# A change to a kernel

A Trainium2 kernel in raw Bass. Each change is traced through the code before it is run; then its result is given, and at the end why.

## The inputs

The reference program's inputs, by name, type and shape:

~~~text
L0_attn_x: float32 [16, 256, 128]
L0_attn_x_r: float32 [1, 1, 128]
L0_attn_x_w: float32 [1, 1, 128]
L0_attn_x_k: float32 [1, 1, 128]
L0_attn_x_v: float32 [1, 1, 128]
L0_attn_x_a: float32 [1, 1, 128]
L0_attn_x_g: float32 [1, 1, 128]
L0_attn_W_r: float32 [128, 128]
L0_attn_W_w: float32 [128, 128]
L0_attn_W_k: float32 [128, 128]
L0_attn_W_v: float32 [128, 128]
L0_attn_W_a: float32 [128, 128]
L0_attn_W_g: float32 [128, 128]
L0_attn_W_out: float32 [128, 128]
L0_attn_b_out: float32 [128]
L0_attn_gn_w: float32 [128]
L0_attn_gn_b: float32 [128]
L0_ffn_Wg: float32 [4, 128, 4]
L0_ffn_bg: float32 [4, 4]
L0_ffn_W1: float32 [4, 128, 512]
L0_ffn_b1: float32 [4, 512]
L0_ffn_W2: float32 [4, 512, 128]
L0_ffn_b2: float32 [4, 128]
~~~

## The kernel

This version passes the check below. Parts that the changes do not touch are left out, as marked.

~~~python
import numpy as np
import concourse.bass as bass
from concourse import mybir
from contextlib import ExitStack
D = 128
SEQS, LEN = 16, 256
TOK = SEQS * LEN
E, F, R = 4, 512, 4
FT = F // D
BLK = 512
NB = TOK // BLK
TPB = BLK // D
RP = 32
RT = BLK // RP
TURNS = R * NB
STEPS = TURNS * E
PASSES = TURNS // 2
GRP, GW = 16, 8
LN_EPS = 1e-5
GN_EPS = 0.00064
RSQRT_SEED = float(0x5F3759DF)
WARM_UP = 40
SPLIT_PASSES = 3
TAIL_PASS = PASSES - 3
DMA = 16
SPLITS = 5
QUADS = 4
def batch_of(k):
    return k if k < NB else NB + (k - NB) // QUADS
WG_AT = (QUADS - 1) * RP
P_R, P_W, P_K, P_V, P_A, P_G = range(6)
assert PASSES == SEQS and BLK == 2 * LEN
def mixer_gated_experts(nc, x, proj_t, mixes, wout_t, chan_vecs, wg, bg, w1, b1, w2, b2, cw_scratch, out):
    f32 = mybir.dt.float32
    f32r = mybir.dt.float32r
    i32 = mybir.dt.int32
    ALU = mybir.AluOpType
    ACT = mybir.ActivationFunctionType
    AX = mybir.AxisListType
    with ExitStack() as ctx:
        def sb(name, shape, dt=f32):
            return ctx.enter_context(nc.sbuf_tensor(name, shape, dt))
        def bank(name):
            return ctx.enter_context(nc.psum_tensor(name, [128, 512], f32))
        def sem(name):
            return ctx.enter_context(nc.semaphore(name))
        xn_t = sb("xn_t", [128, SEQS, LEN + 1])
        cur = sb("cur", [128, TOK])
# ... lines 49 to 61 left out
        ident = sb("ident", [128, 128])
# ... lines 63 to 65 left out
        tmp = sb("tmp", [128, 2, BLK])
# ... lines 67 to 94 left out
        th, o, xr = (sb(n, [128, 2, BLK]) for n in ("th", "o", "xr"))
# ... lines 96 to 103 left out
        rb = bank("r_bank")
        pb = bank("p_bank")
# ... lines 106 to 115 left out
        edge_zeroed, summed = sem("edge_zeroed"), sem("summed")
        cur_split = sem("cur_split")
        up_done = sem("up_done")
        gelu_done = sem("gelu_done")
        g_hi_done = sem("g_hi_done")
        g_lo_done = sem("g_lo_done")
        down_done = sem("down_done")
        combined = sem("combined")
        r_full, r_empty = sem("r_full"), sem("r_empty")
        p_full, p_empty = sem("p_full"), sem("p_empty")
        lgd_ready, lgth_ready = sem("lgd_ready"), sem("lgth_ready")
        cw_ready, cw_saved = sem("cw_ready"), sem("cw_saved")
        cwb_ready = [sem(f"cwb_ready{q}") for q in range(2)]
        xm_ready = sem("xm_ready")
        m_ready, mn_ready, go_ready = sem("m_ready"), sem("mn_ready"), sem("go_ready")
        dve_step = sem("dve_step")
        th_ready, z_ready = sem("th_ready"), sem("z_ready")
        x_again = [sem(f"x_again{q}") for q in range(2)]
        stored = [sem(f"stored{q}") for q in range(2)]
        def as_f32(ap):
            return ap.bitcast(f32)
        def norm_scale(engine, off, tiles):
            for c in tiles:
                h, t = c // TPB, c % TPB
                ins = engine.tensor_scalar(xn_st[:, h, t * D:(t + 1) * D], cur[:, off + c * D:off + (c + 1) * D],
                                           mean[:, c:c + 1], rstd[:, c:c + 1], ALU.subtract, ALU.mult)
                if t == TPB - 1:
                    ins.then_inc(xn_ready, 1)
        GATEW, SMALL, MIXW = 2, 4, 2
        J_RW, J_AG, J_KV, J_MIXED, J_MN, J_S = range(6)
        JOBS = 6
        def norming(i):
            return i < SPLIT_PASSES
        def ending(i):
            return i >= TAIL_PASS
        def routed(i):
            return SPLIT_PASSES <= i <= TAIL_PASS and i % 2 == 1
# ... lines 153 to 167 left out
        R_BEFORE = 3
# ... lines 169 to 172 left out
        r_jobs[PASSES - 1, "end_7"] = R_BEFORE + len(r_jobs)
        def end_job(b):
            i = TAIL_PASS + b // 2
            if i < PASSES:
                return r_jobs[i, "end_odd" if b % 2 else "end_even"]
            return r_jobs[PASSES - 1, f"end_{b}"]
        def splits_at(i, t):
            if norming(i):
                return {3: (2 * i + 2,), 7: (2 * i + 3,)}.get(t, ())
            if i == SPLIT_PASSES:
                return {1: (2 * i + 2, 2 * i + 3), 3: (2 * i + 4, 2 * i + 5)}.get(t, ())
            if i <= TAIL_PASS:
                return {1: (2 * i + 4,), 3: (2 * i + 5,)}.get(t, ())
            return ()
        block = ctx.enter_context(nc.Block())
        @block.sync
        def _(sp):
            def load_x(c):
                sp.dma_start(cur[:, c * BLK:(c + 1) * BLK].rearrange("p (t d) -> p t d", t=TPB),
                             x[c * BLK:(c + 1) * BLK, :].rearrange("(t p) d -> p t d", p=128)).then_inc(x_loaded[c], DMA)
            load_x(0)
            load_x(1)
            for e in range(E):
                sp.dma_start(w1_raw[:, e, :], w1[e]).then_inc(w1_loaded[e], DMA)
            sp.dma_start(w2_raw, w2.rearrange("e (t p) h -> p (e t) h", p=128)).then_inc(w2_loaded, DMA)
            sp.dma_start(b1_c[:, :], b1).then_inc(small_loaded, DMA)
            sp.dma_start(vec[:, :], chan_vecs).then_inc(small_loaded, DMA)
            sp.dma_start(mix[:, :], mixes).then_inc(small_loaded, DMA)
            sp.dma_start(b2_c[:, :], b2).then_inc(small_loaded, DMA)
            sp.dma_start(wo_raw, wout_t).then_inc(mixw_loaded, DMA)
            sp.dma_start(proj_raw, proj_t.rearrange("d (k j) -> d k j", k=6)).then_inc(mixw_loaded, DMA)
            for c in range(2, NB):
                load_x(c)
            def spread_gates(k):
                q, n = k % 2, batch_of(k)
                row = RP * (k % QUADS if k >= NB else 0)
                sp.wait_ge(cw_ready, n + 1)
                if k >= 2:
                    sp.wait_ge(combined, 2 + E * (k - 1))
                sp.dma_start(cw_scratch[q].rearrange("p c -> (p c)").rearrange("(e t c) -> t e c", e=E, t=RT),
                             cw[row:row + RT, n % 2, :].rearrange("t (e c) -> t e c", e=E)).then_inc(cw_saved, DMA)
                sp.wait_ge(cw_saved, DMA * (k + 1))
                sp.dma_start(cw_b[:, q, :],
                             cw_scratch[q].rearrange("p c -> (p c)").partition_broadcast(128)).then_inc(cwb_ready[q], DMA)
            def load_x_again(b):
                if b >= 2:
                    sp.wait_ge(r_empty, end_job(b - 2) + 1)
                sp.dma_start(xr[:, b % 2, :].rearrange("p (t d) -> p t d", t=TPB),
                             x[b * BLK:(b + 1) * BLK, :].rearrange("(t p) d -> p t d", p=128)).then_inc(x_again[b % 2], DMA)
            def store(b):
                sp.wait_ge(r_empty, end_job(b) + 1)
                sp.dma_start(out[b * BLK:(b + 1) * BLK, :].rearrange("(t p) d -> p t d", p=128),
                             o[:, b % 2, :].rearrange("p (t d) -> p t d", t=TPB)).then_inc(stored[b % 2], DMA)
            spread_gates(0)
            for i in range(TAIL_PASS):
                spread_gates(2 * i + 1)
                spread_gates(2 * i + 2)
            for i in range(TAIL_PASS, PASSES):
                b = 2 * (i - TAIL_PASS)
                load_x_again(b)
                load_x_again(b + 1)
                spread_gates(2 * i + 1)
                store(b)
                if i < PASSES - 1:
                    spread_gates(2 * i + 2)
                else:
                    load_x_again(NB - 2)
                store(b + 1)
            load_x_again(NB - 1)
            store(NB - 2)
            store(NB - 1)
            for q in range(2):
                sp.wait_ge(stored[q], DMA * (NB // 2))
        @block.gpsimd
        def _(pool):
            pool.memset(ident[:, :], 0.0).then_inc(made, 1)
            pool.memset(ahead[:, :, :, :], 0.0).then_inc(made, 1)
            pool.wait_ge(made, 2)
            pool.affine_select(out=ident[:, :], in_=ident[:, :], compare_op=ALU.not_equal, fill=1.0,
                               base=0, pattern=[[-1, 128]], channel_multiplier=1).then_inc(made, 1)
            pool.memset(cw_e[:, :, :], 0.0).then_inc(gates_padded, 1)
            pool.memset(xn_t[:, :, 0:1], 0.0).then_inc(edge_zeroed, 1)
            for e in range(E):
                pool.wait_ge(hi_split, e + 1)
                nc.gpsimd.tensor_tensor(w1_lo[:, e, :], w1_raw[:, e, :], as_f32(w1_hi[:, e, :]),
                                        ALU.subtract).then_inc(lo_split, 1)
            for e in range(E):
                h = slice(e * FT, (e + 1) * FT)
                pool.wait_ge(hi_split, E + e + 1)
                nc.gpsimd.tensor_tensor(w2_lo[:, h, :], w2_raw[:, h, :], as_f32(w2_hi[:, h, :]),
                                        ALU.subtract).then_inc(lo_split, 1)
            pool.wait_ge(hi_split, 2 * E + 2)
            nc.gpsimd.tensor_tensor(wo_lo[:, :], wo_raw, as_f32(wo_hi[:, :]), ALU.subtract).then_inc(lo_split, 1)
            nc.gpsimd.tensor_tensor(pj_lo[:, :, :], proj_raw, as_f32(pj_hi[:, :, :]), ALU.subtract).then_inc(lo_split, 1)
            for i in range(PASSES):
                for t in range(8):
                    s = 8 * i + t
                    if norming(i) and (1 if i > 0 else 3) <= t <= 4:
                        pool.wait_ge(rstd_ready, i + 2)
                        if t >= 3:
                            pool.wait_ge(xn_ready, 2 * i + 3)
                        norm_scale(nc.gpsimd, (i + 1) * (2 * BLK), (2 * t - 2, 2 * t - 1))
                    pool.wait_ge(combined, s + 3)
                    if s > 0:
                        pool.wait_ge(summed, DMA * s)
                    pool.dma_start(cur[:, s // E % NB * BLK:(s // E % NB + 1) * BLK], tmp[:, t % 2, :],
                                   accum_op=ALU.add).then_inc(summed, DMA)
        @block.scalar
        def _(act):
            act.dma_start(wg_c[:, :, :], wg.rearrange("d (r e) -> d r e", r=R)).then_inc(gate_loaded, DMA)
            act.dma_start(bg_b[:, :], bg.partition_broadcast(128)).then_inc(gate_loaded, DMA)
            act.wait_ge(made, 3)
            nc.scalar.activation(th[:, 0, 0:1], ident[:, 0:1], ACT.Gelu_apprx_tanh)
            for e in range(E):
                act.wait_ge(w1_loaded[e], DMA)
                nc.scalar.activation(w1_hi[:, e, :], w1_raw[:, e, :], ACT.Copy).then_inc(hi_split, 1)
            def router_tanh(k):
                n, p = batch_of(k), slice(0, RP if k < NB else QUADS * RP)
                act.wait_ge(lgd_ready, n + 1)
                nc.scalar.activation(lg_th[p, :], lg_d[p, :], ACT.Tanh).then_inc(lgth_ready, 1)
            def hidden(s1, e, gb, first=None, between=None):
                if first is not None:
                    first()
                if s1 == 0:
                    act.wait_ge(lo_split, E)
                else:
                    act.wait_ge(down_done, s1)
                for half in range(2):
                    for ft in (2 * half, 2 * half + 1):
                        act.wait_ge(up_done, 4 * s1 + ft + 1)
                        nc.scalar.activation(g[:, gb, ft * BLK:(ft + 1) * BLK], hb[ft][:, :], ACT.Gelu_apprx_tanh,
                                             bias=b1_c[:, e * FT + ft:e * FT + ft + 1]).then_inc(gelu_done, 1)
                    act.wait_ge(gelu_done, 4 * s1 + 2 * half + 2)
                    h = slice(half * FT * BLK // 2, (half + 1) * FT * BLK // 2)
                    nc.scalar.activation(g_hi[:, gb, h], g[:, gb, h], ACT.Copy).then_inc(g_hi_done, 1)
                    if half == 0 and between is not None:
                        between()
            def one_pass(i):
                def take_rw():
                    act.wait_ge(p_full, JOBS * i + J_RW + 1)
                    nc.scalar.activation(rw[:, :, :], pb[:, :].rearrange("p (a t) -> p a t", a=2), ACT.Tanh,
                                         scale=0.5).then_inc(p_empty, 1)
                def take_ag():
                    act.wait_ge(p_full, JOBS * i + J_AG + 1)
                    nc.scalar.activation(ag[:, :, :], pb[:, :].rearrange("p (a t) -> p a t", a=2), ACT.Tanh,
                                         scale=0.5).then_inc(p_empty, 1)
                def take_kv():
                    act.wait_ge(p_full, JOBS * i + J_KV + 1)
                    nc.scalar.activation(kv[:, 0, :], pb[:, 0:LEN], ACT.Tanh)
                    nc.scalar.activation(kv[:, 1, :], pb[:, LEN:2 * LEN], ACT.Copy).then_inc(p_empty, 1)
                def take_s():
                    act.wait_ge(p_full, JOBS * i + J_S + 1)
                    nc.scalar.activation(xn_t[:, i, 1:LEN + 1], pb[:, 0:LEN],
                                         ACT.Identity, bias=vec[:, 2:3]).then_inc(p_empty, 1)
                first = {1: take_rw, 2: take_ag, 3: take_kv, 7: take_s}
                between = {}
                if i <= SPLIT_PASSES:
                    between[2] = lambda: router_tanh(2 * i + 1)
                if norming(i) or routed(i):
                    between[6] = lambda: router_tanh(2 * i + 2)
                if ending(i):
                    b = 2 * (i - TAIL_PASS)
                    between[0] = lambda: end_tanh(b)
                    between[4] = lambda: end_tanh(b + 1)
                if i == PASSES - 1:
                    between[6] = lambda: end_tanh(NB - 2)
                for t in range(8):
                    if i == PASSES - 1 and t == 7:
                        take_s()
                    else:
                        hidden(8 * i + t + 1, (t + 1) % 4, (t + 1) % 2, first.get(t), between.get(t))
            def end_tanh(b):
                act.wait_ge(summed, DMA * (STEPS - E * (NB - b - 1)))
                if b >= 2:
                    act.wait_ge(r_full, end_job(b - 2) + 1)
                nc.scalar.activation(th[:, b % 2, :], cur[:, b * BLK:(b + 1) * BLK], ACT.Tanh,
                                     scale=0.5).then_inc(th_ready, 1)
            act.wait_ge(w2_loaded, DMA)
            for e in range(E):
                h = slice(e * FT, (e + 1) * FT)
                nc.scalar.activation(w2_hi[:, h, :], w2_raw[:, h, :], ACT.Copy).then_inc(hi_split, 1)
            act.wait_ge(mixw_loaded, DMA * MIXW)
            nc.scalar.activation(wo_hi[:, :], wo_raw, ACT.Copy).then_inc(hi_split, 1)
            nc.scalar.activation(pj_hi[:, :, :], proj_raw, ACT.Copy).then_inc(hi_split, 1)
            router_tanh(0)
            act.wait_ge(small_loaded, DMA * SMALL)
            hidden(0, 0, 0)
            act.wait_ge(lo_split, 2 * E)
            for i in range(PASSES):
                one_pass(i)
            end_tanh(NB - 1)
        @block.vector
        def _(dve):
            class Own:
                n = 0
            def link(ins):
                Own.n += 1
                ins.then_inc(dve_step, 1)
                dve.wait_ge(dve_step, Own.n)
            def inverse_root(v, n, out):
                a, b, t = y0[:, 0:n], y1[:, 0:n], yt[:, 0:n]
                link(nc.vector.tensor_scalar(a.bitcast(i32), v.bitcast(i32), -0.5, RSQRT_SEED, ALU.mult, ALU.add))
                for target in (b, a, out):
                    link(nc.vector.tensor_tensor(t, a, a, ALU.mult))
                    link(nc.vector.scalar_tensor_tensor(out=t, in0=t, scalar=-0.5, in1=v, op0=ALU.mult, op1=ALU.mult))
                    last = nc.vector.scalar_tensor_tensor(out=target, in0=t, scalar=1.5, in1=a, op0=ALU.add, op1=ALU.mult)
                    if target is not out:
                        link(last)
                    a = target
                return last
            def norm_stats(off, loaded=None):
                for t in range(2 * TPB):
                    if loaded is not None and t % TPB == 0:
                        dve.wait_ge(loaded[t // TPB], DMA)
                    last = nc.vector.bn_stats(stats[:, t, :], cur[:, off + t * D:off + (t + 1) * D])
                link(last)
                mean_a, sq_a, mean_b, sq_b = (stats[:, :, n] for n in (1, 2, 4, 5))
                nc.vector.tensor_tensor(mean[:, :], mean_a, mean_b, ALU.add)
                link(nc.vector.tensor_tensor(mdif[:, :], mean_a, mean_b, ALU.subtract))
                nc.vector.tensor_scalar(mean[:, :], mean[:, :], 0.5, None, ALU.mult)
                nc.vector.tensor_tensor(veps[:, :], sq_a, sq_b, ALU.add)
                link(nc.vector.tensor_tensor(mdif[:, :], mdif[:, :], mdif[:, :], ALU.mult))
                link(nc.vector.tensor_scalar(veps[:, :], veps[:, :], 1.0 / D, LN_EPS, ALU.mult, ALU.add))
                link(nc.vector.scalar_tensor_tensor(out=veps[:, :], in0=mdif[:, :], scalar=0.25, in1=veps[:, :],
                                                    op0=ALU.mult, op1=ALU.add))
            def norm_root():
                inverse_root(veps[:, :], 2 * TPB, rstd[:, :]).then_inc(rstd_ready, 1)
            def store_block(seq, off, job):
                dve.wait_ge(r_full, job + 1)
                dve.wait_ge(edge_zeroed, 1)
                xb = xn_t[:, seq:seq + 2, 1:LEN + 1]
                nc.vector.tensor_scalar(xb, rb[:, :].rearrange("p (b t) -> p b t", b=2), 1.0, None,
                                        ALU.mult).then_inc(r_empty, 1)
                dve.wait_ge(r_empty, job + 1)
                link(nc.vector.tensor_scalar(cur[:, off:off + BLK].rearrange("p (b t) -> p b t", b=2), xb, 1.0, None,
                                             ALU.mult))
            def split_cur(k):
                off, q = k % NB * BLK, k % SPLITS
                if k >= NB:
                    dve.wait_ge(summed, DMA * E * (k - NB + 1))
                if k >= SPLITS:
                    dve.wait_ge(up_done, E * FT * (k - SPLITS + 1))
                if k == 0 or k % NB == QUADS - 1 and k > NB:
                    nc.vector.tensor_scalar(wg_pad[:, WG_AT:WG_AT + 2 * E], as_f32(wg_hl[:, k // NB, :]), 1.0, None,
                                            ALU.mult)
                nc.vector.tensor_scalar(cur_hi[:, q, :], cur[:, off:off + BLK], 1.0, None, ALU.mult).then_inc(cur_split, 1)
                dve.wait_ge(cur_split, 2 * k + 1)
                nc.vector.tensor_tensor(cur_lo[:, q, :], cur[:, off:off + BLK], as_f32(cur_hi[:, q, :]),
                                        ALU.subtract).then_inc(cur_split, 1)
            def router_scores(k, job):
# ... lines 423 to 426 left out
                dve.wait_ge(r_full, job + 1)
                nc.vector.transpose(lgt[p, :, :].rearrange("p t c -> p (t c)"), rb[p, :]).then_inc(r_empty, 1)
                dve.wait_ge(r_empty, job + 1)
                link(nc.vector.tensor_tensor(l3, lgt[p, :, 0:E], lgt[p, :, E:2 * E], ALU.add))
                link(nc.vector.tensor_tensor(l3, l3, bg3, ALU.add))
# ... lines 432 to 444 left out
                nc.vector.scalar_tensor_tensor(out=lg_d[p, :].rearrange("p (t e) -> p t e", e=E),
                                               in0=sel_sum[p, :].unsqueeze(2).to_broadcast([rows, RT, E]), scalar=-0.5,
                                               in1=l3, op0=ALU.mult, op1=ALU.add).then_inc(lgd_ready, 1)
            def router_gates(k):
                n, p = batch_of(k), slice(0, RP if k < NB else QUADS * RP)
                dve.wait_ge(lgth_ready, n + 1)
                link(nc.vector.scalar_tensor_tensor(out=cw_e[p, :, 0:RT].rearrange("p e t -> p t e"),
                                                    in0=lg_th[p, :].rearrange("p (t e) -> p t e", e=E), scalar=1.0,
                                                    in1=half_sel[p, :].rearrange("p (t e) -> p t e", e=E),
                                                    op0=ALU.add, op1=ALU.mult))
                if n >= 2:
                    dve.wait_ge(cw_saved, DMA * (n - 1 if n < NB + 2 else NB + QUADS * (n - 1 - NB)))
                nc.vector.transpose(cw[p, n % 2, :], cw_e[p, :, :].rearrange("p e t -> p (e t)")).then_inc(cw_ready, 1)
            def g_low_part(s1, gb):
                for half in range(2):
                    dve.wait_ge(g_hi_done, 2 * s1 + half + 1)
                    h = slice(half * FT * BLK // 2, (half + 1) * FT * BLK // 2)
                    nc.vector.tensor_tensor(g_lo[:, gb, h], g[:, gb, h], as_f32(g_hi[:, gb, h]),
                                            ALU.subtract).then_inc(g_lo_done, 1)
            def combine(i, t):
                s, q, e = 8 * i + t, t // 4, t % 4
                dve.wait_ge(down_done, s + 2)
                if e == 0:
                    dve.wait_ge(cwb_ready[q], DMA * (i + 1))
                if s >= 2:
                    dve.wait_ge(summed, DMA * (s - 1))
                nc.vector.scalar_tensor_tensor(out=tmp[:, t % 2, :], in0=yb[t % 2][:, :], scalar=b2_c[:, e:e + 1],
                                               in1=cw_b[:, q, e * BLK:(e + 1) * BLK],
                                               op0=ALU.add, op1=ALU.mult).then_inc(combined, 1)
            norm_stats(0, x_loaded)
            norm_root()
            dve.wait_ge(rstd_ready, 1)
            norm_scale(nc.vector, 0, range(2 * TPB))
            dve.wait_ge(gate_loaded, DMA * GATEW)
            nc.vector.tensor_scalar(wg_hl[:, :, 0:E], wg_c[:, :, :], 1.0, None, ALU.mult).then_inc(wg_split, 1)
            dve.wait_ge(wg_split, 1)
            nc.vector.tensor_tensor(wg_hl[:, :, E:2 * E], wg_c[:, :, :], as_f32(wg_hl[:, :, 0:E]),
                                    ALU.subtract).then_inc(wg_split, 1)
            dve.wait_ge(wg_split, 2)
            dve.wait_ge(r_full, 1)
            nc.vector.tensor_scalar(cur[:, 0:BLK], rb[:, :], 1.0, None, ALU.mult).then_inc(r_empty, 1)
            dve.wait_ge(r_empty, 1)
            split_cur(0)
            dve.wait_ge(edge_zeroed, 1)
            nc.vector.tensor_scalar(xn_t[:, 0:2, 1:LEN + 1], cur[:, 0:BLK].rearrange("p (b t) -> p b t", b=2), 1.0,
# ... lines 490 to 495 left out
            nc.vector.tensor_scalar(gnw4[:, :], vec[:, 0:1], 0.25, None, ALU.mult)
            nc.vector.tensor_scalar(gnb2[:, :], vec[:, 1:2], 0.5, None, ALU.mult).then_inc(combined, 2)
            g_low_part(0, 0)
            store_block(2, BLK, 2)
# ... lines 500 to 504 left out
            def mixer_input(i, job, kinds):
                xs = xn_t[:, i, :]
                if job == 0:
                    link(nc.vector.tensor_tensor(xx[:, :], xs[:, 0:LEN], xs[:, 1:LEN + 1], ALU.subtract))
                else:
                    dve.wait_ge(xm_ready, 6 * i + 2 * job)
                for n, k in enumerate(kinds):
                    last = nc.vector.scalar_tensor_tensor(out=xm[:, n, :], in0=xx[:, :], scalar=mix[:, k:k + 1],
                                                          in1=xs[:, 1:LEN + 1], op0=ALU.mult, op1=ALU.add)
                link(last)
                b = job % 2
                if job == 2:
                    dve.wait_ge(p_full, JOBS * i + J_RW + 1)
                nc.vector.tensor_scalar(xm_hi[:, b, :, :], xm[:, :, :], 1.0, None, ALU.mult).then_inc(xm_ready, 1)
                dve.wait_ge(xm_ready, 6 * i + 2 * job + 1)
                nc.vector.tensor_tensor(xm_lo[:, b, :, :], xm[:, :, :], as_f32(xm_hi[:, b, :, :]),
                                        ALU.subtract).then_inc(xm_ready, 1)
            def mixer_scan(i):
                dve.wait_ge(p_empty, JOBS * i + J_KV + 1)
                nc.vector.tensor_scalar(dec[:, :], rw[:, 1, :], -0.5, 0.5, ALU.mult, ALU.add)
                link(nc.vector.scalar_tensor_tensor(out=uk[:, :], in0=ag[:, 0, :], scalar=1.0, in1=kv[:, 0, :],
                                                    op0=ALU.add, op1=ALU.mult))
                link(nc.vector.scalar_tensor_tensor(out=u[:, :], in0=uk[:, :], scalar=0.5, in1=kv[:, 1, :],
                                                    op0=ALU.mult, op1=ALU.mult))
                link(nc.vector.tensor_tensor_scan(st[:, :], dec[:, :], u[:, :], 0.0, ALU.mult, ALU.add))
                nc.vector.scalar_tensor_tensor(out=mixed[:, :], in0=rw[:, 0, :], scalar=1.0, in1=st[:, :],
                                               op0=ALU.add, op1=ALU.mult).then_inc(m_ready, 1)
            def mixer_norm(i):
                dve.wait_ge(p_full, JOBS * i + J_MIXED + 1)
                m3 = pb[:, 0:2 * D].rearrange("p (g c) -> p g c", c=GW)
                link(nc.vector.tensor_reduce(gsum[:, :], m3, AX.X, ALU.add))
                nc.vector.scalar_tensor_tensor(out=cen[:, :].rearrange("p (g c) -> p g c", c=GW),
                                               in0=gsum[:, :].unsqueeze(2).to_broadcast([128, 2 * GRP, GW]),
                                               scalar=-1.0 / GW, in1=m3, op0=ALU.mult, op1=ALU.add).then_inc(p_empty, 1)
                dve.wait_ge(p_empty, JOBS * i + J_MIXED + 1)
                link(nc.vector.tensor_tensor(sq[:, :], cen[:, :], cen[:, :], ALU.mult))
                link(nc.vector.tensor_reduce(gvar[:, :], sq[:, :].rearrange("p (g c) -> p g c", c=GW), AX.X, ALU.add))
                link(nc.vector.tensor_scalar(gvar[:, :], gvar[:, :], 1.0 / (4 * GW), GN_EPS, ALU.mult, ALU.add))
                link(inverse_root(gvar[:, :], 2 * GRP, rt[:, :]))
                nc.vector.tensor_tensor(mn[:, :].rearrange("p (g c) -> p g c", c=GW),
                                        cen[:, :].rearrange("p (g c) -> p g c", c=GW),
                                        rt[:, :].unsqueeze(2).to_broadcast([128, 2 * GRP, GW]),
                                        ALU.mult).then_inc(mn_ready, 1)
            def mixer_gate(i):
                dve.wait_ge(p_full, JOBS * i + J_MN + 1)
                nc.vector.tensor_scalar(gn[:, :], pb[:, 0:LEN], gnw4[:, :], gnb2[:, :], ALU.mult,
                                        ALU.add).then_inc(p_empty, 1)
                dve.wait_ge(p_empty, JOBS * i + J_MN + 1)
                link(nc.vector.scalar_tensor_tensor(out=gated[:, :], in0=ag[:, 1, :], scalar=1.0, in1=gn[:, :],
                                                    op0=ALU.add, op1=ALU.mult))
                nc.vector.tensor_scalar(go_hi[:, :], gated[:, :], 1.0, None, ALU.mult).then_inc(go_ready, 1)
                dve.wait_ge(go_ready, 2 * i + 1)
                nc.vector.tensor_tensor(go_lo[:, :], gated[:, :], as_f32(go_hi[:, :]), ALU.subtract).then_inc(go_ready, 1)
            def end_product(b):
                q = b % 2
                dve.wait_ge(th_ready, b + 1)
                link(nc.vector.scalar_tensor_tensor(out=th[:, q, :], in0=th[:, q, :], scalar=1.0,
                                                    in1=cur[:, b * BLK:(b + 1) * BLK], op0=ALU.add, op1=ALU.mult))
                nc.vector.scalar_tensor_tensor(out=z[:, q, :].rearrange("p (b t) -> p b t", b=2),
                                               in0=th[:, q, :].rearrange("p (b t) -> p b t", b=2), scalar=0.5,
                                               in1=xn_t[:, 2 * b:2 * b + 2, 1:LEN + 1], op0=ALU.mult,
                                               op1=ALU.mult).then_inc(z_ready, 1)
            def end_output(b, job):
                q = b % 2
                dve.wait_ge(r_full, job + 1)
                dve.wait_ge(x_again[q], DMA * (b // 2 + 1))
                if b >= 2:
                    dve.wait_ge(stored[q], DMA * (b // 2))
                nc.vector.tensor_tensor(o[:, q, :], rb[:, :], xr[:, q, :], ALU.add).then_inc(r_empty, 1)
            def one_pass(i):
                b = 2 * (i - TAIL_PASS)
                for t in range(8):
                    s = 8 * i + t
                    if t == 0:
                        mixer_input(i, 0, (P_R, P_W))
                        if i == 0:
                            norm_stats(2 * BLK)
                        elif norming(i):
                            norm_root()
                    elif t == 1:
                        mixer_input(i, 1, (P_A, P_G))
                        if ending(i):
                            end_product(b)
                    elif t == 2:
                        mixer_input(i, 2, (P_K, P_V))
                        if i == 0:
                            norm_root()
                            dve.wait_ge(rstd_ready, 2)
                            norm_scale(nc.vector, 2 * BLK, range(TPB))
                    elif t == 3:
                        if ending(i):
                            end_output(b, r_jobs[i, "end_even"])
                        mixer_scan(i)
                        if norming(i):
                            store_block(4 * i + 4, i * (2 * BLK) + 2 * BLK, r_jobs[i, "norm_even"])
                    elif t == 4:
                        mixer_norm(i)
                    elif t == 5:
                        if ending(i):
                            end_product(b + 1)
                    elif t == 6:
                        mixer_gate(i)
                        if i + 1 < SPLIT_PASSES:
                            dve.wait_ge(xn_ready, 2 * i + 4)
                            norm_stats((i + 2) * (2 * BLK))
                    elif t == 7:
                        if norming(i):
                            store_block(4 * i + 6, i * (2 * BLK) + 3 * BLK, r_jobs[i, "norm_odd"])
                        if ending(i):
                            end_output(b + 1, r_jobs[i, "end_odd"])
                        if i == PASSES - 1:
                            end_product(NB - 2)
                    for k in splits_at(i, t):
                        split_cur(k)
                    if s + 1 < STEPS:
                        g_low_part(s + 1, (t + 1) % 2)
                    if t == 1 and i <= SPLIT_PASSES:
                        router_scores(2 * i + 1, r_jobs[i, "logits_odd"])
                    elif t == 2 and i <= SPLIT_PASSES:
                        router_gates(2 * i + 1)
                    elif t == 5 and norming(i):
                        router_scores(2 * i + 2, r_jobs[i, "logits_even"])
                    elif t == 5 and routed(i):
                        router_scores(2 * i + 2, r_jobs[i, "logits_four"])
                    elif t == 6 and (norming(i) or routed(i)):
                        router_gates(2 * i + 2)
                    combine(i, t)
            for i in range(PASSES):
                one_pass(i)
            end_output(NB - 2, end_job(NB - 2))
            dve.wait_ge(p_empty, JOBS * PASSES)
            end_product(NB - 1)
            end_output(NB - 1, end_job(NB - 1))
        @block.tensor
        def _(pe):
            def mm3(out_ap, w_hi, w_lo, v_hi, v_lo, start=True, stop=True):
                nc.tensor.matmul(out_ap, w_hi, v_lo, start=start, stop=False)
                nc.tensor.matmul(out_ap, w_lo, v_hi, start=False, stop=False)
                return nc.tensor.matmul(out_ap, w_hi, v_hi, start=False, stop=stop)
            def turn(job, src, tiles, ready, count, first=False):
                pe.wait_ge(ready, count)
                if not first:
                    pe.wait_ge(r_empty, job)
                for t in range(tiles):
                    ins = nc.tensor.transpose(rb[:, t * D:(t + 1) * D], src[:, t * D:(t + 1) * D], ident[:, :])
                    if first and t == 0:
                        ins.then_inc(down_done, 1)
                ins.then_inc(r_full, 1)
            def turn_mixer(i, job, src, ready):
                pe.wait_ge(ready, i + 1)
                pe.wait_ge(p_empty, JOBS * i + job)
                for t in range(2):
                    ins = nc.tensor.transpose(pb[:, t * D:(t + 1) * D], src[:, t * D:(t + 1) * D], ident[:, :])
                ins.then_inc(p_full, 1)
            def up(s1, e, q, split):
                first = s1 == 0
                if split is not None:
                    pe.wait_ge(cur_split, split)
                for ft in range(FT):
                    if not first:
                        pe.wait_ge(gelu_done, 4 * s1 + ft - 3)
                    w = slice(ft * D, (ft + 1) * D)
                    mm3(hb[ft][:, :], w1_hi[:, e, w], w1_lo[:, e, w], cur_hi[:, q, :], cur_lo[:, q, :]).then_inc(up_done, 1)
            def down(s, e, b):
                pe.wait_ge(combined, s + 1)
                for ft in range(FT):
                    if ft % 2 == 0:
                        pe.wait_ge(g_hi_done, 2 * s + ft // 2 + 1)
                    hi = g_hi[:, b, ft * BLK:(ft + 1) * BLK]
                    nc.tensor.matmul(yb[b][:, :], w2_hi[:, e * FT + ft, :], hi, start=(ft == 0), stop=False)
                    nc.tensor.matmul(yb[b][:, :], w2_lo[:, e * FT + ft, :], hi, start=False, stop=False)
                for ft in range(FT):
                    if ft % 2 == 0:
                        pe.wait_ge(g_lo_done, 2 * s + ft // 2 + 1)
                    last = nc.tensor.matmul(yb[b][:, :], w2_hi[:, e * FT + ft, :], g_lo[:, b, ft * BLK:(ft + 1) * BLK],
                                            start=False, stop=(ft == FT - 1))
                last.then_inc(down_done, 1)
            def logits_one(k, job):
                pe.wait_ge(cur_split, 2 * (k + 1))
                pe.wait_ge(r_empty, job)
                w = wg_pad[:, WG_AT:WG_AT + 2 * E]
                nc.tensor.matmul(rb[0:2 * E, :], w, cur_lo[:, k % SPLITS, :], start=True, stop=False)
                nc.tensor.matmul(rb[0:2 * E, :], w, cur_hi[:, k % SPLITS, :], start=False, stop=True).then_inc(r_full, 1)
            def logits_four(k, job):
                pe.wait_ge(r_empty, job)
                for n in range(QUADS):
                    pe.wait_ge(cur_split, 2 * (k + n + 1))
                    w = wg_pad[:, WG_AT - RP * n:WG_AT - RP * n + 128]
                    q = (k + n) % SPLITS
                    nc.tensor.matmul(rb[:, :], w, cur_lo[:, q, :], start=(n == 0), stop=False)
                    last = nc.tensor.matmul(rb[:, :], w, cur_hi[:, q, :], start=False, stop=(n == QUADS - 1))
                last.then_inc(r_full, 1)
            def project(i, job, kinds):
                pe.wait_ge(xm_ready, 6 * i + 2 * job + 2)
                if job > 0:
                    pe.wait_ge(p_empty, JOBS * i + job)
                for n, k in enumerate(kinds):
                    last = mm3(pb[:, n * LEN:(n + 1) * LEN], pj_hi[:, k, :], pj_lo[:, k, :],
                               xm_hi[:, job % 2, n, :], xm_lo[:, job % 2, n, :])
                last.then_inc(p_full, 1)
            def one_pass(i):
                b = 2 * (i - TAIL_PASS)
                for t in range(8):
                    s1 = 8 * i + t + 1
                    if s1 < STEPS:
                        k = s1 // E
                        up(s1, s1 % E, k % SPLITS, 2 * (k + 1) if s1 % E == 0 else None)
                    if norming(i) and t == 3:
                        turn(r_jobs[i, "norm_even"], xn_st[:, 0, :], TPB, xn_ready, 2 * i + 3)
                    if norming(i) and t == 7:
                        turn(r_jobs[i, "norm_odd"], xn_st[:, 1, :], TPB, xn_ready, 2 * i + 4)
                    down(8 * i + t, t % 4, t % 2)
                    if t == 0:
                        if i <= SPLIT_PASSES:
                            logits_one(2 * i + 1, r_jobs[i, "logits_odd"])
                        project(i, 0, (P_R, P_W))
                    elif t == 1:
                        project(i, 1, (P_A, P_G))
                    elif t == 2:
                        project(i, 2, (P_K, P_V))
                        if ending(i):
                            turn(r_jobs[i, "end_even"], z[:, 0, :], TPB, z_ready, b + 1)
                    elif t == 3:
                        turn_mixer(i, J_MIXED, mixed, m_ready)
                    elif t == 4 and norming(i):
                        logits_one(2 * i + 2, r_jobs[i, "logits_even"])
                    elif t == 4 and routed(i):
                        logits_four(2 * i + 2, r_jobs[i, "logits_four"])
                    elif t == 5:
                        turn_mixer(i, J_MN, mn, mn_ready)
                    elif t == 6:
                        pe.wait_ge(go_ready, 2 * i + 2)
                        pe.wait_ge(p_empty, JOBS * i + J_S)
                        mm3(pb[:, 0:LEN], wo_hi[:, :], wo_lo[:, :], go_hi[:, :], go_lo[:, :]).then_inc(p_full, 1)
                        if ending(i):
                            turn(r_jobs[i, "end_odd"], z[:, 1, :], TPB, z_ready, b + 2)
                    elif t == 7 and i == PASSES - 1:
                        turn(r_jobs[i, "end_6"], z[:, 0, :], TPB, z_ready, NB - 1)
            pe.wait_ge(made, 3)
            for _ in range(WARM_UP):
                nc.tensor.transpose(pb[:, 0:D], ident[:, :], ident[:, :])
            turn(0, xn_st[:, 0, :], TPB, xn_ready, 1, first=True)
            logits_one(0, 1)
            pe.wait_ge(lo_split, 1)
            up(0, 0, 0, 2)
            turn(2, xn_st[:, 1, :], TPB, xn_ready, 2)
            pe.wait_ge(lo_split, 2 * E + 2)
            for i in range(PASSES):
                one_pass(i)
            turn(end_job(NB - 1), z[:, 1, :], TPB, z_ready, NB)
def kernel(**inputs):
    import concourse.bacc as _bacc
    from concourse.bass_utils import run_bass_kernel_spmd as _run
    a = {k: np.asarray(v) for k, v in inputs.items()}
    kinds = "rwkvag"
    host = {
        "x": a["L0_attn_x"].reshape(TOK, D),
        "proj_t": np.concatenate([a[f"L0_attn_W_{k}"].T for k in kinds], axis=1),
        "mixes": np.stack([a[f"L0_attn_x_{k}"].reshape(D) for k in kinds], axis=1),
        "wout_t": a["L0_attn_W_out"].T,
        "chan_vecs": np.stack([a["L0_attn_gn_w"], a["L0_attn_gn_b"], a["L0_attn_b_out"]], axis=1),
        "wg": a["L0_ffn_Wg"].transpose(1, 0, 2).reshape(D, R * E),
        "bg": a["L0_ffn_bg"].reshape(R * E),
        "w1": a["L0_ffn_W1"],
        "b1": a["L0_ffn_b1"].reshape(E * FT, D).T,
        "w2": a["L0_ffn_W2"],
        "b2": a["L0_ffn_b2"].T,
    }
    nc = _bacc.Bacc("TRN2", target_bir_lowering=False, num_devices=1)
    arrays, args = {}, []
    for name, v in host.items():
        v = np.ascontiguousarray(v)
        arrays[f"in_{name}"] = v
        args.append(nc.dram_tensor(f"in_{name}", v.shape, mybir.dt.from_np(v.dtype), kind="ExternalInput").ap())
    scratch = nc.dram_tensor("cw_scratch", (2, RP, RT * E), mybir.dt.float32, kind="Internal").ap()
    out = nc.dram_tensor("out_0", (TOK, D), mybir.dt.float32, kind="ExternalOutput").ap()
    mixer_gated_experts(nc, *args, scratch, out)
    r = _run(nc, [arrays], core_ids=[0])
    return r.results[0]["out_0"].reshape(SEQS, LEN, D)
~~~

## The check

Each version is built for the chip and then run in the instruction-level simulator with its race detector on. The run must end, and the outputs must be finite and agree with the reference within bounds. A version can fail by a data race, a semaphore race, a deadlock, NaN or inf, wrong values, a read of memory that it has not written, or a refusal by the build. The simulator fills memory that was never written with NaN and refuses most reads of bytes that still belong to an earlier tile. The race detector takes semaphore waits and drains, with what follows from them, as order. Queue order serves between TensorE's matmuls and transposes, except in the row-tile case below; on another engine it does not order a compute instruction's write after an earlier compute instruction's read, whatever the distance. It also counts as data races, when nothing orders them, two engines on one PSUM bank and 32-partition quadrant, reads included; two matmuls from different row tiles of one tiling mode into one bank and quadrant; and two Pool instructions in which different Q7 cores both read or both write the same 16 partitions, the cores being counted from each operand's start partition. A wait on an engine's compute instruction covers its earlier compute instructions. Most reads of SBUF or PSUM bytes last written under another tensor's name are refused, padding included.

## Change 1, to the kernel above

~~~diff
--- before.py
+++ after.py
@@ -22,6 +22,7 @@
 WARM_UP = 40
 SPLIT_PASSES = 3
 TAIL_PASS = PASSES - 3
+ADDED_BY_DVE = 2
 DMA = 16
 SPLITS = 5
 QUADS = 4
@@ -130,6 +131,9 @@
         m_ready, mn_ready, go_ready = sem("m_ready"), sem("mn_ready"), sem("go_ready")
         dve_step = sem("dve_step")
         th_ready, z_ready = sem("th_ready"), sem("z_ready")
+        added, scaled = sem("added"), sem("scaled")
+        half_turned, half_done = sem("half_turned"), sem("half_done")
+        last_stored = sem("last_stored")
         x_again = [sem(f"x_again{q}") for q in range(2)]
         stored = [sem(f"stored{q}") for q in range(2)]
         def as_f32(ap):
@@ -240,9 +244,12 @@
                 store(b + 1)
             load_x_again(NB - 1)
             store(NB - 2)
-            store(NB - 1)
-            for q in range(2):
-                sp.wait_ge(stored[q], DMA * (NB // 2))
+            sp.wait_ge(half_done, 1)
+            sp.dma_start(out[(NB - 1) * BLK:(NB - 1) * BLK + BLK // 2, :].rearrange("(t p) d -> p t d", p=128),
+                         o[:, 1, 0:BLK // 2].rearrange("p (t d) -> p t d", t=TPB // 2)).then_inc(last_stored, DMA)
+            sp.wait_ge(stored[0], DMA * (NB // 2))
+            sp.wait_ge(stored[1], DMA * (NB // 2 - 1))
+            sp.wait_ge(last_stored, 2 * DMA)
         @block.gpsimd
         def _(pool):
             pool.memset(ident[:, :], 0.0).then_inc(made, 1)
@@ -272,6 +279,8 @@
                         if t >= 3:
                             pool.wait_ge(xn_ready, 2 * i + 3)
                         norm_scale(nc.gpsimd, (i + 1) * (2 * BLK), (2 * t - 2, 2 * t - 1))
+                    if s >= STEPS - ADDED_BY_DVE:
+                        continue
                     pool.wait_ge(combined, s + 3)
                     if s > 0:
                         pool.wait_ge(summed, DMA * s)
@@ -342,7 +351,10 @@
                     else:
                         hidden(8 * i + t + 1, (t + 1) % 4, (t + 1) % 2, first.get(t), between.get(t))
             def end_tanh(b):
-                act.wait_ge(summed, DMA * (STEPS - E * (NB - b - 1)))
+                if b == NB - 1:
+                    act.wait_ge(added, ADDED_BY_DVE)
+                else:
+                    act.wait_ge(summed, DMA * (STEPS - E * (NB - b - 1)))
                 if b >= 2:
                     act.wait_ge(r_full, end_job(b - 2) + 1)
                 nc.scalar.activation(th[:, b % 2, :], cur[:, b * BLK:(b + 1) * BLK], ACT.Tanh,
@@ -361,6 +373,9 @@
             for i in range(PASSES):
                 one_pass(i)
             end_tanh(NB - 1)
+            act.wait_ge(half_done, 2)
+            act.dma_start(out[(NB - 1) * BLK + BLK // 2:NB * BLK, :].rearrange("(t p) d -> p t d", p=128),
+                          o[:, 1, BLK // 2:BLK].rearrange("p (t d) -> p t d", t=TPB // 2)).then_inc(last_stored, DMA)
         @block.vector
         def _(dve):
             class Own:
@@ -471,6 +486,13 @@
                 nc.vector.scalar_tensor_tensor(out=tmp[:, t % 2, :], in0=yb[t % 2][:, :], scalar=b2_c[:, e:e + 1],
                                                in1=cw_b[:, q, e * BLK:(e + 1) * BLK],
                                                op0=ALU.add, op1=ALU.mult).then_inc(combined, 1)
+                if s >= STEPS - ADDED_BY_DVE:
+                    last = cur[:, s // E % NB * BLK:(s // E % NB + 1) * BLK]
+                    dve.wait_ge(summed, DMA * (STEPS - ADDED_BY_DVE))
+                    dve.wait_ge(combined, s + 3)
+                    if s > STEPS - ADDED_BY_DVE:
+                        dve.wait_ge(added, s - STEPS + ADDED_BY_DVE)
+                    nc.vector.tensor_tensor(last, last, tmp[:, t % 2, :], ALU.add).then_inc(added, 1)
             norm_stats(0, x_loaded)
             norm_root()
             dve.wait_ge(rstd_ready, 1)
@@ -555,14 +577,22 @@
                 nc.vector.tensor_scalar(go_hi[:, :], gated[:, :], 1.0, None, ALU.mult).then_inc(go_ready, 1)
                 dve.wait_ge(go_ready, 2 * i + 1)
                 nc.vector.tensor_tensor(go_lo[:, :], gated[:, :], as_f32(go_hi[:, :]), ALU.subtract).then_inc(go_ready, 1)
+            def end_scaled(b):
+                sx = xn_t[:, 2 * b:2 * b + 2, 1:LEN + 1]
+                if b == NB - 1:
+                    dve.wait_ge(p_empty, JOBS * PASSES)
+                    dve.wait_ge(added, ADDED_BY_DVE)
+                else:
+                    dve.wait_ge(summed, DMA * (STEPS - E * (NB - b - 1)))
+                nc.vector.scalar_tensor_tensor(out=sx, in0=cur[:, b * BLK:(b + 1) * BLK].rearrange("p (b t) -> p b t", b=2),
+                                               scalar=0.5, in1=sx, op0=ALU.mult, op1=ALU.mult).then_inc(scaled, 1)
             def end_product(b):
                 q = b % 2
                 dve.wait_ge(th_ready, b + 1)
-                link(nc.vector.scalar_tensor_tensor(out=th[:, q, :], in0=th[:, q, :], scalar=1.0,
-                                                    in1=cur[:, b * BLK:(b + 1) * BLK], op0=ALU.add, op1=ALU.mult))
+                dve.wait_ge(scaled, b + 1)
                 nc.vector.scalar_tensor_tensor(out=z[:, q, :].rearrange("p (b t) -> p b t", b=2),
-                                               in0=th[:, q, :].rearrange("p (b t) -> p b t", b=2), scalar=0.5,
-                                               in1=xn_t[:, 2 * b:2 * b + 2, 1:LEN + 1], op0=ALU.mult,
+                                               in0=th[:, q, :].rearrange("p (b t) -> p b t", b=2), scalar=1.0,
+                                               in1=xn_t[:, 2 * b:2 * b + 2, 1:LEN + 1], op0=ALU.add,
                                                op1=ALU.mult).then_inc(z_ready, 1)
             def end_output(b, job):
                 q = b % 2
@@ -584,6 +614,7 @@
                     elif t == 1:
                         mixer_input(i, 1, (P_A, P_G))
                         if ending(i):
+                            end_scaled(b)
                             end_product(b)
                     elif t == 2:
                         mixer_input(i, 2, (P_K, P_V))
@@ -601,6 +632,7 @@
                         mixer_norm(i)
                     elif t == 5:
                         if ending(i):
+                            end_scaled(b + 1)
                             end_product(b + 1)
                     elif t == 6:
                         mixer_gate(i)
@@ -613,7 +645,7 @@
                         if ending(i):
                             end_output(b + 1, r_jobs[i, "end_odd"])
                         if i == PASSES - 1:
-                            end_product(NB - 2)
+                            end_scaled(NB - 2)
                     for k in splits_at(i, t):
                         split_cur(k)
                     if s + 1 < STEPS:
@@ -631,10 +663,17 @@
                     combine(i, t)
             for i in range(PASSES):
                 one_pass(i)
+            end_product(NB - 2)
+            end_scaled(NB - 1)
+            end_product(NB - 1)
             end_output(NB - 2, end_job(NB - 2))
-            dve.wait_ge(p_empty, JOBS * PASSES)
-            end_product(NB - 1)
-            end_output(NB - 1, end_job(NB - 1))
+            dve.wait_ge(x_again[(NB - 1) % 2], DMA * (NB // 2))
+            dve.wait_ge(stored[(NB - 1) % 2], DMA * (NB // 2 - 1))
+            for n in range(2):
+                h = slice(n * BLK // 2, (n + 1) * BLK // 2)
+                dve.wait_ge(half_turned, n + 1)
+                nc.vector.tensor_tensor(o[:, (NB - 1) % 2, h], (rb, pb)[n][:, 0:BLK // 2], xr[:, (NB - 1) % 2, h],
+                                        ALU.add).then_inc(half_done, 1)
         @block.tensor
         def _(pe):
             def mm3(out_ap, w_hi, w_lo, v_hi, v_lo, start=True, stop=True):
@@ -751,7 +790,14 @@
             pe.wait_ge(lo_split, 2 * E + 2)
             for i in range(PASSES):
                 one_pass(i)
-            turn(end_job(NB - 1), z[:, 1, :], TPB, z_ready, NB)
+            pe.wait_ge(z_ready, NB)
+            pe.wait_ge(r_empty, end_job(NB - 1))
+            pe.wait_ge(p_empty, JOBS * PASSES)
+            for t in range(TPB):
+                ins = nc.tensor.transpose((rb, pb)[t // 2][:, t % 2 * D:(t % 2 + 1) * D], z[:, 1, t * D:(t + 1) * D],
+                                          ident[:, :])
+                if t % 2 == 1:
+                    ins.then_inc(half_turned, 1)
 def kernel(**inputs):
     import concourse.bacc as _bacc
     from concourse.bass_utils import run_bass_kernel_spmd as _run
~~~

### Trace

1. Hunks in order.
- `ADDED_BY_DVE = 2`; new semaphores `added`, `scaled`, `half_turned`, `half_done`, `last_stored`.
- SP: `store(7)` becomes a half store of `o[:,1,0:256]` after `half_done>=1`; new final waits.
- Pool: the accumulate DMAs for s = 126, 127 are skipped.
- ACT `end_tanh(7)` waits on `added`; ACT stores `o[:,1,256:512]`.
- DVE `combine`: adds `tmp` into `cur` block 7 for s = 126, 127.
- `end_scaled` writes `xn_t[:,2b:2b+2,1:]` in place; `end_product` loses its write of `th` and read of `cur`.
- `end_product(6)` moves out of pass 15; tail reordered; block 7 output in halves from `rb`, `pb`.
- PE: last turn split over `rb` and `pb`.

2. Numbers: NB = 8, TURNS = 32, STEPS = 128, PASSES = 16, TAIL_PASS = 13. Tail passes 13, 14, 15 have b = 0, 2, 4. Steps 124 to 127 hit block `s//4 % 8 = 7`.

3. `summed` now tops out at 126·16 = 2016. Remaining waits: `combine` needs 16(s−1) ≤ 2016 at s = 127; `end_tanh(6)` and `end_scaled(6)` need 16·(128−4) = 1984; `split_cur` at most k = 31, 16·4·24 = 1536; the new wait 16·126 = 2016. All reachable. Pool still waits `summed >= DMA*s` before issuing, so one DMA is in flight at a time and multiples of 16 are unambiguous.

4. DVE adds. `combined` starts with 2, so combine s brings it to s+3; the wait `combined >= s+3` covers the write of `tmp[:,t%2]`. s = 126: `summed >= 2016` covers DMAs 124, 125 into block 7. s = 127: `added >= 1` orders it after the add at 126. Overwrite of `tmp[:,1]` at 127: last reader is DMA 125, covered by `summed >= 16·126`. Both inputs in SBUF from partition 0, out equal to in0: legal.

5. `end_scaled(b)` reads of `cur`: block b is final after step 96+4b+3, i.e. `summed >= 16(100+4b)`, which is the formula. Is it reachable? b = 0 at pass 13, t = 1: needs DMA 99, and combine 104 is already issued. b = 6 at pass 15, t = 7: needs DMA 123, combine 126 issued. No cycle. b = 7 waits on `added >= 2`.

6. `end_scaled(b)` against ACT's `take_s`, which writes `xn_t[:,i,1:]`. b = 6 needs sequences 12, 13; `mixer_scan(15)` waited `p_empty >= 93`, past take_s(13) at count 84. b = 0 at pass 13: DVE waited `p_empty` in pass 12 past take_s(0), (1). b = 5 needs 10, 11: covered likewise. b = 7 waits `p_empty >= 96`, take_s(15). Earlier DVE reads of those rows by `mixer_input` precede take_s through `xm_ready`, PE and `p_full`. The mixer of pass i reads only `xn_t[:,i]`, never a sequence already scaled, since 2b+1 < i in the loop.

7. Values: before, 0.5·(th+1)·cur·xn; after, (th+1)·(0.5·cur·xn). Equal up to rounding. `scaled` counts b = 0..7 in order; `end_product` waits `scaled >= b+1`.

8. `th` overwrite: `end_tanh(b)` waits `r_full >= end_job(b-2)+1`, the turn that waited `z_ready` from `end_product(b-2)`, the reader of `th[:,q]`. For b = 7: end_job(5) is pass 15 "end_odd", closed.

9. `z` overwrite by `end_product(b)` after PE's read of `z[:,q]` for b−2: `th_ready >= b+1` comes from an ACT instruction issued after the wait on `r_full >= end_job(b-2)+1`. Transitively closed for b = 6 (`z[:,0]`, job of block 4) and b = 7 (`z[:,1]`, block 5).

10. Deadlock from moving `end_product(6)`? PE at pass 15, t = 7 runs `down(127)` and then `turn(end_6)` waiting `z_ready >= 7`. DVE's `combine(15,7)` waits `down_done >= 129`, given by `down(127)` (the first turn adds 1), issued before the turn. Then `end_product(6)` needs `th_ready >= 7` from ACT's `between[6]`, which needs only `summed >= 1984` and end_job(4). `end_scaled(7)` needs take_s(15), which needs `p_full` J_S from PE t = 6. `end_product(7)` needs `end_tanh(7)`: `added >= 2` done, end_job(5) done at PE t = 6. `turn(end_6)` also waits `r_empty >= job`, from `end_output(5)` at DVE t = 7, earlier. `end_output(6)` needs `x_again[0] >= 64` and `stored[0] >= 48`: SP's `load_x_again(6)` and `store(4)` depend on end_job(4) only. No cycle.

11. SP tail: `load_x_again(7)` waits on `r_empty` of end_job(5); `store(6)` on `end_output(6)`; then `half_done`. DVE's `x_again[1] >= 64` counts loads 1, 3, 5, 7; `stored[1] >= 48` counts stores 1, 3, 5, so `o[:,1]` is free. Final waits: `stored[0]` 64, `stored[1]` 48, `last_stored` 32, all reached.

12. PE's last block. `r_empty >= end_job(7)`: the printed line makes end_7 the last job, so the count covers all prior jobs including `end_output(6)`'s read of `rb`; the rest of the `r_jobs` table is left out. `p_empty >= 96` covers take_s(15)'s read of `pb`. t = 0, 1 write `rb[:,0:256]`, t = 2, 3 write `pb[:,0:256]`; `half_turned` is incremented at t = 1 and 3.

13. Bank conflict? DVE n = 0 reads `rb` after `half_turned >= 1` while PE writes `pb`. The Trainium skill, "PSUM — Partial Sum Buffer", forbids two engines on one bank and quadrant; `rb` and `pb` are separate `[128,512]` fp32 tensors, a full bank each. n = 1 reads `pb` after the last transpose; ACT's last `pb` read precedes through PE's `p_empty` wait. Matmuls complete in program order, so the increment on t = 1 covers t = 0. One PSUM input per add, all read columns freshly written. Layout: `z` tiles 0, 1 give tokens 0..255, matching `xr[:,1,0:256]` and the `(t p)` store with t = 2.

14. `last_stored`: two DMAs from SP and ACT share it, in flight together. The Trainium skill, "DMA: Bandwidth & Descriptors", warns that an intermediate count on a shared semaphore says nothing; the sole wait is for the full 32, which needs both. `half_done` 1 and 2 come from DVE in order; `added` likewise. Output rows of the two stores are disjoint, 3584..3839 and 3840..4095, as are the `o` halves; SP's read of half 0 overlaps only DVE's write of half 1.

15. Neighbours on DVE: ACT's `end_tanh(7)` and `end_scaled(7)` both only read `cur` block 7, after `added >= 2`. The add at 126 writes block 7; its earlier readers, `split_cur(31)` at pass 13, are ordered by the waits on `combined` of later DVE instructions. The removed `r_full`, `r_empty` increments for job 7 have no remaining waiter: `store(7)` and `end_output(7)` are gone.

16. Weighing: no unreachable count, unordered pair or illegal operand appears. The riskiest new access is PE's write of `rb` and `pb` in the last block, closed by `pe.wait_ge(r_empty, end_job(NB - 1))` and `pe.wait_ge(p_empty, JOBS * PASSES)`; next the shared `last_stored`, waited only at its total. The forecast is a pass.

Verdict before the run: it passes the check (chance of passing: 82 in 100).

### Result

The version passed the check. It also gave the right result on a Trainium2 chip.

## Why change 1 passed

A near version failed with a data race:

~~~text
PsumBankConflict: PSUM bank conflict (core 0): DVE READ(r_bank) and the earlier PE WRITE(r_bank) both use PSUM bank 6, partitions 0-31, and nothing orders them: the earlier instruction is PE instruction #3640 and engine DVE is only synchronized with PE instructions through #3638.
Prior Instruction I-10591 :  PE Matmult out=[dt.float32@r_bank_set+384:[[512, 128], [1, 128]]] in=[dt.float32@ident_set:[[128, 128], [1, 128]], dt.float32@th_set+896:[[1024, 128], [1, 128]]] start_tensor_calc=True stop_tensor_calc=True is_transpose=True tile_size=(128, 128) tile_position=(0, 0)  update:S[half_turned]++1
[cut]
~~~

From that version to this one:

~~~diff
--- before.py
+++ after.py
@@ -673,5 +673,5 @@
                 h = slice(n * BLK // 2, (n + 1) * BLK // 2)
                 dve.wait_ge(half_turned, n + 1)
-                nc.vector.tensor_tensor(o[:, (NB - 1) % 2, h], rb[:, h], xr[:, (NB - 1) % 2, h],
+                nc.vector.tensor_tensor(o[:, (NB - 1) % 2, h], (rb, pb)[n][:, 0:BLK // 2], xr[:, (NB - 1) % 2, h],
                                         ALU.add).then_inc(half_done, 1)
         @block.tensor
@@ -793,6 +793,8 @@
             pe.wait_ge(z_ready, NB)
             pe.wait_ge(r_empty, end_job(NB - 1))
+            pe.wait_ge(p_empty, JOBS * PASSES)
             for t in range(TPB):
-                ins = nc.tensor.transpose(rb[:, t * D:(t + 1) * D], z[:, 1, t * D:(t + 1) * D], ident[:, :])
+                ins = nc.tensor.transpose((rb, pb)[t // 2][:, t % 2 * D:(t % 2 + 1) * D], z[:, 1, t * D:(t + 1) * D],
+                                          ident[:, :])
                 if t % 2 == 1:
                     ins.then_inc(half_turned, 1)
~~~

The exposed place is the last block, where VectorE starts reading PSUM after only two of four transposes. The rule is in the Trainium skill, "PSUM — Partial Sum Buffer": two engines may not use one bank and quadrant at once, even on disjoint columns. The check enforces the same rule.

The near version sent all four transposes to `rb[:, t * D:(t + 1) * D]`. The message names a PE write at `r_bank_set+384` that increments `half_turned`, which is t = 3, PE instruction #3640. VectorE was synchronized only through #3638, two earlier, which is t = 1. The DVE read is therefore likely the n = 0 add of `rb[:, h]`, columns 0 to 255, after `half_turned >= 1`. The columns were disjoint and the bank was shared.

This version writes `(rb, pb)[t // 2]` and reads `(rb, pb)[n][:, 0:BLK // 2]`. Tiles 2 and 3 land in `pb` while VectorE reads `rb`, and `pb` is read only after `half_turned >= 2`. The added `pe.wait_ge(p_empty, JOBS * PASSES)` orders the new `pb` writes after ScalarE's last `take_s` read; `pe.wait_ge(z_ready, NB)` already carries that order, because `end_scaled(7)` waits for the same `p_empty` count before `end_product(7)`. Before the change, `end_output` read `rb` only after `r_full`, which `turn` increments on its last transpose.

The trace in hindsight. The forecast was right. Step 13 decided it by finding `rb` and `pb` in separate banks; step 16 ranked PE's waits above that split.

Step 10 is false in "depend on end_job(4) only": both DMAs also queue behind `spread_gates(31)`, which waits for `combined >= 122`. Its "needs only" for `between[6]` likewise leaves out ScalarE's queue, where `hidden(127)` first waits for `down_done >= 127`. No cycle follows.

Steps 1, 8 and 9 took `z` as separate from `th`, though its declaration is left out. The message shows the transpose reading `th_set+896` (512 + 384), so `z` likely aliases `th`. The `r_full` wait in `end_tanh` still orders the overwrite. Step 12 rested on the left-out `r_jobs` table; the pass settles that doubt and the shared `last_stored`.

To carry over. When a PSUM result is split so that a reader starts before TensorE has finished, check that the part being read and the part still being written lie in different banks or quadrants, not just different columns. Check too that a borrowed bank is first released by its last reader.
